# A change to a kernel

A Trainium2 kernel in raw Bass. Each change is traced through the code before it is run; then its result is given, and at the end why.

## The kernel

This version passes the check below. Parts that the changes do not touch are left out, as marked.

~~~python
from contextlib import ExitStack
import concourse.bass as bass
from concourse import mybir
F32 = mybir.dt.float32
BF16 = mybir.dt.bfloat16
F32R = mybir.dt.float32r
U32 = mybir.dt.uint32
ALU = mybir.AluOpType
ACT = mybir.ActivationFunctionType
AX_X = mybir.AxisListType.X
P = 128
NEG = -1.0e30
BIG = 3.0e38
BAND_KEYS = 362
def build(nc, t):
    x_in, out = t["x"], t["out"]
    B, C, H, W = x_in.shape
    HW = H * W
    N = B * HW
    assert C == P and W == 32 and B == 2
# ... lines 21 to 28 stand in the diff
    BUFS = 4
    D = C
    HEADS = t["L1_attn_Wqkv"].shape[1] // (3 * D)
    GROUP_AT = [0]
# ... lines 33 to 37 left out
    E = t["L1_ffn_Wr"].shape[1]
    FF = t["L1_ffn_W1"].shape[2]
    FC = FF // P
    TOPK = 2
    CAPACITY = float(-(-N * 1.25 // E))
    def segments(section, image):
        first_row = (2 * section + image) * HW
        pieces = []
        for r in range(3):
            lo, hi = GROUP_AT[r], GROUP_AT[r + 1]
# ... lines 48 to 55 left out
    with ctx:
        def sb(name, shape, dt=F32):
            return ctx.enter_context(nc.sbuf_tensor(name, shape, dt))
        def sem(name):
            return ctx.enter_context(nc.semaphore(name))
        ps = ctx.enter_context(nc.psum_tensor("ps", [P, 8 * 512], F32))
        def bank(n, lo=0, hi=512, rows=P):
            return ps[0:rows, n * 512 + lo:n * 512 + hi]
        def slot(n, lo=0, hi=1024):
            return ps[:, n * 1024 + lo:n * 1024 + hi]
        ident = sb("ident", [P, P])
        ident_b = sb("ident_b", [P, P], BF16)
# ... lines 68 to 73 stand in the diff
        conv_ws = sb("conv_ws", [P, 2, 3, C])
# ... lines 75 to 89 stand in the diff
        w2 = sb("w2", [P, E, FC, D])
        wr = sb("wr", [P, E])
        score_scale = sb("score_scale", [P, 1])
        br = sb("br", [1, E])
        xq = sb("xq", [P, N])
# ... lines 95 to 104 stand in the diff
        conv_o = conv_e[:, :, :].rearrange("p b n -> p (b n)")[:, 0:N]
        x1 = sb("x1", [P, N])
        ROWS = N // P
# ... lines 108 to 110 left out
        norm_eps = sb("norm_eps", [P, 1])
        st = sb("st", [P, 64])
        bn6 = sb("bn6", [P, 6, 6])
        table_probe = sb("table_probe", [P, 8])
        with ExitStack() as early:
            probs = early.enter_context(nc.sbuf_tensor("probs", [P, BUFS, KEYS], F32))
            probsT = early.enter_context(nc.sbuf_tensor("probsT", [P, BUFS, KEYS], F32))
            conv_q_hi = early.enter_context(nc.sbuf_tensor("conv_q_hi", [P, N], F32R))
            conv_q_lo = early.enter_context(nc.sbuf_tensor("conv_q_lo", [P, N], F32R))
        with ExitStack() as middle:
            kT_hi, kT_lo, qT_hi, qT_lo = (
                middle.enter_context(nc.sbuf_tensor(n, [P, 2, HW], F32R)) for n in ("kT_hi", "kT_lo", "qT_hi", "qT_lo"))
# ... lines 123 to 128 left out
        hid_lo = sb("hid_lo", [P, 2, FC, 512], F32R)
        w1_hi = sb("w1_hi", [P, 2, TOPK, FF], F32R)
        w1_lo = sb("w1_lo", [P, 2, TOPK, FF], F32R)
        negmax = sb("negmax", [P, BUFS])
        psums = sb("psums", [P, BUFS])
# ... lines 134 to 140 stand in the diff
        xn_hi = sb("xn_hi", [P, N], F32R)
        xn_lo = sb("xn_lo", [P, N], F32R)
        exps = sb("exps", [P, 2, HW], BF16)
# ... lines 144 to 173 left out
        top_i = sb("top_i", [P, 2, E], U32)
        b1s = sb("b1s", [P, 2, TOPK, FC])
        b2s = sb("b2s", [P, 2, TOPK])
        hid = conv_o[:, :].rearrange("p (n f c) -> p n f c", n=2, f=FC)
        tokens_out = xv[:, :, :].rearrange("p b n -> p (b n)")
# ... lines 179 to 199 stand in the diff
        vb_ps, vb_sb, vbT_ps, vbT_sb = (sem(n) for n in ("vb_ps", "vb_sb", "vbT_ps", "vbT_sb"))
        def ln_sems(k):
            return {n: sem(f"ln{k}_{n}") for n in (
                "mean", "centred", "square", "var", "sqrt", "rstd", "spread", "out")}
        LN = [ln_sems(k) for k in range(3)]
        hi_ready, k_split, q_full, q_split = (sem(n) for n in ("hi_ready", "k_split", "q_full", "q_split"))
        staged, job_ps, exp_done, tile_maxed, diag_saved = (sem(n) for n in (
            "w_head_staged", "job_ps", "exp_done", "tile_maxed", "diag_saved"))
        bq_ready = sem("bq_ready")
        a_exp, a_sum, a3_ready, aT_ps, aT_sb = (sem(n) for n in ("a_exp", "a_sum", "a3_ready", "aT_ps", "aT_sb"))
        xv_ready = sem("xv_ready")
        v_staged = [sem(f"v_staged{p}") for p in range(2)]
        ab_ps = [sem(f"ab_ps{b}") for b in range(2)]
        xs_sb = [sem(f"xs_sb{b}") for b in range(2)]
        xs_used = [sem(f"xs_used{b}") for b in range(2)]
        t1_ready, t1_beta = sem("t1_ready"), sem("t1_beta")
        mb_ready, lg_ps, r_in, r_exp = (sem(n) for n in ("mb_ready", "logits_ps", "r_in", "r_exp"))
        idx_ready, w1_ready, w2_ready = sem("idx_ready"), sem("w1_ready"), sem("w2_ready")
        h_ps, h_full, h_sb, h_lo, y_ps, u_ready = (sem(n) for n in (
            "h_ps", "h_full", "h_sb", "h_lo", "y_ps", "u_ready"))
        xn_hi_ready, xn_lo_ready = sem("xn_hi_ready"), sem("xn_lo_ready")
        out_ready = sem("out_ready")
        LN_PARTS = [((0, 1, 2, 3),), ((0, 1, 2, 3),), ((0, 1, 2), (3,))]
# ... lines 223 to 245 stand in the diff
                           ap=[list(start.ap[0]), [RUN, P // RUN], [RUN + 1, RUN]])
        THIRDS = ((0, 22, 0), (22, 43, 2), (43, 64, 1))
        def in_loop(eng, first, end, body, *tail):
            for i in range(first):
# ... lines 250 to 274 left out
        SLOTS = 4
        block = ctx.enter_context(nc.Block())
        @block.sync
# ... lines 278 to 297 stand in the diff
            sp.dma_start(wr[:, :], t["L1_ffn_Wr"]).then_inc(ffn_in, 16)
            sp.dma_start(br[:, :], t["L1_ffn_br"].rearrange("(a e) -> a e", a=1)).then_inc(ffn_in, 16)
            of = out.rearrange("b c h w -> c b (h w)")
            for n in range(4):
                sp.wait_ge(out_ready, n + 1)
                b, half = n // 2, n % 2
                sp.dma_start(of[:, b, half * 512:(half + 1) * 512],
                             conv_o[:, n * 512:(n + 1) * 512]).then_inc(out_sem, 16)
            sp.wait_ge(out_sem, 64)
        @block.gpsimd
        def _(pool):
            g = nc.gpsimd
            count = [0]
            def step(inst):
# ... lines 312 to 317 stand in the diff
            pool.wait_ge(ident_made, 1)
            g.tensor_copy(ident_b[:, :], ident[:, :]).then_inc(consts, 1)
            g.memset(ones[:, :], 1.0).then_inc(consts, 1)
            g.memset(mean_w[:, :], 1.0 / C).then_inc(consts, 1)
            gv = group_w[:, :].rearrange("p (g k) -> p g k", k=GN_SIZE)
# ... lines 323 to 332 stand in the diff
            g.affine_select(out=row_sel[:, :, :], in_=row_sel[:, :, :], compare_op=ALU.not_equal, fill=1.0,
                            base=0, pattern=[[-1, ROWS], [0, P]], channel_multiplier=1).then_inc(norm_consts, 1)
            step(g.memset(head_sel[:, :, :], 0.0))
            for part in range(3):
                inst = g.affine_select(out=head_sel[:, :, :], in_=head_sel[:, :, :], compare_op=ALU.not_equal,
                                       fill=1.0, base=-part * HEADS, pattern=[[-1, HEADS], [0, P]],
                                       channel_multiplier=1)
                if part < 2:
                    step(inst)
                else:
                    inst.then_inc(consts, 1)
# ... lines 344 to 355 stand in the diff
                src = wqkv[:, :, :, at_head(h)].rearrange("p j d o -> p j (d o)")
                g.tensor_copy(w_head[:, 0, :, :], src).then_inc(staged, 1)
                g.tensor_tensor(w_head[:, 1, :, :], src, score_scale[:, 0:1].broadcast_to([P, 3 * D])
                                .rearrange("p (j d) -> p j d", j=3), ALU.mult).then_inc(staged, 1)
            stage(0)
            pool.wait_ge(vb_sb, 1)
            for part, (src, rest) in enumerate(((vb, vb_rest), (vb_rest, vb), (vb, None))):
                for copy in range(3):
                    g.tensor_copy(vb3[:, :, part, copy, :], src[:, :, :]).then_inc(vb3_ready, 1)
# ... lines 365 to 367 left out
            def queries_remainder(b, count):
                pool.wait_ge(q_full, count * 3 + 3)
# ... lines 370 to 383 left out
                            pool.wait_ge(job_ps, PRE + h * PER_HEAD + tensor_jobs(False).index(("queries", 1, 0)) + 1)
# ... lines 385 to 401 left out
            for c in range(4):
                pool.wait_ge(xn_hi_ready, c + 1)
                at = slice(c * 512, (c + 1) * 512)
# ... lines 405 to 408 left out
            for b in range(2):
                for k in range(TOPK):
# ... lines 411 to 415 left out
                    g.tensor_tensor(w1_lo[:, b, k, :], chosen, w1_hi[:, b, k, :].bitcast(F32), ALU.subtract)\
                        .then_inc(w1_ready, 1)
        @block.scalar
# ... lines 419 to 447 stand in the diff
                a.activation(conv_q_hi[:, c * 512:(c + 1) * 512], bank(JOB_BANK["q", c]), ACT.Identity,
                             bias=conv_b[:, 0, c // 2:c // 2 + 1]).then_inc(q_sb, 1)
            def take_job(kind, c):
                if kind == "k":
# ... lines 452 to 454 left out
            act.wait_ge(cb_sb, 3)
            for kind, c in FIRST_JOBS:
                take_job(kind, c)
            for s in range(CONV_STEPS):
                n = conv_at(s, LAG_T)
                if n is not None:
                    act.wait_ge(ct_ps, n + 1)
                    a.copy(probsT[:, n % BUFS, :], bank(out_bank(n), 0, KEYS)).then_inc(ct_sb, 1)
                n = conv_at(s, 0)
                if n is not None:
                    act.wait_ge(cm_sb, n + 1)
                    a.activation(probs[:, n % BUFS, 0:BAND], probs[:, n % BUFS, 0:BAND], ACT.Exp,
                                 bias=negmax[:, n % BUFS:n % BUFS + 1], scale=-1.0,
                                 accum_out=psums[:, n % BUFS:n % BUFS + 1]).then_inc(ce_sb, 1)
                n = conv_at(s, LAG_V)
                if n is not None:
                    b, i = n // PER_IMAGE, n % PER_IMAGE
                    act.wait_ge(co_ps, n + 1)
                    if n == 0:
                        act.wait_ge(zeroed, 2)
# ... lines 475 to 480 stand in the diff
                for n in range(first, end):
                    act.wait_ge(f_T_ps, n + 1)
                    a.copy(wvT(n), bank(n)).then_inc(f_T_sb, 1)
            def take_folded(first, end):
                for n in range(first, end):
                    act.wait_ge(f_m_ps, n + 1)
                    a.copy(fold_flat[:, n * 512:(n + 1) * 512], bank(FOLD_AT[n])).then_inc(f_m_sb, 1)
            take_transposed(0, 2)
            act.wait_ge(bn_eps, 1)
            a.activation(st[:, 26:27], st[:, 26:27], ACT.Sqrt).then_inc(bn_root, 1)
# ... lines 491 to 493 left out
            for b in range(2):
                for lo, hi, _ in THIRDS:
                    a.activation(conv_e[:, b, lo * RUN:hi * RUN], conv_e[:, b, lo * RUN:hi * RUN], ACT.Relu,
                                 scale=st[:, 30:31], bias=st[:, 31:32]).then_inc(bn_relu, 1)
            take_transposed(4, FOLD_BANKS)
            def squares_of(k):
                for c in range(4):
                    act.wait_ge(LN[k]["centred"], c + 1)
                    a.activation(squares[:, c * 512:(c + 1) * 512], centred[:, c * 512:(c + 1) * 512],
                                 ACT.Square).then_inc(LN[k]["square"], 1)
# ... lines 504 to 514 left out
            def evacuate(kind, b, h, s, count):
                section = 1 if "keys" in kind else 0
                dst, bias = (kT_hi, bqkv) if section else (qT_hi, bqkv_q)
# ... lines 518 to 522 left out
                if section == 0:
                    for lo, hi, j, _ in groups(section, b):
                        a.activation(queries_full[:, lo:hi], slot(s, lo, hi), ACT.Identity,
                                     bias=bias[:, j, at_head(h)]).then_inc(q_full, 1)
# ... lines 527 to 571 left out
            def gelu(n):
                b, k = n // 4, n % 2
                act.wait_ge(w2_ready, 4 * (b * TOPK + k) + 1)
                for f in range(FC):
# ... lines 576 to 578 left out
                    a.activation(hid[:, n % 2, f, :], bank(2 * (n % 2) + f), ACT.Gelu,
                                 bias=b1s[:, b, k, f:f + 1]).then_inc(h_full, 1)
                for f in range(FC):
# ... lines 582 to 584 left out
                    a.copy(hid_hi[:, n % 2, f, :], hid[:, n % 2, f, :]).then_inc(h_sb, 1)
            def square(c):
                act.wait_ge(LN[2]["centred"], c + 1)
                a.activation(squares[:, c * 512:(c + 1) * 512], centred[:, c * 512:(c + 1) * 512],
                             ACT.Square).then_inc(LN[2]["square"], 1)
# ... lines 590 to 597 left out
            root(2, 1, 6)
        @block.tensor
# ... lines 600 to 644 stand in the diff
                project_job(*STEP_JOB[s])
            pe.wait_ge(mask_in, 16)
            pe.wait_ge(zeroed, 1)
            for s in range(CONV_STEPS):
# ... lines 649 to 670 stand in the diff
                    for k in range(3):
                        last = nc.tensor.transpose(bank(out_bank(n), k * P, (k + 1) * P),
                                                   probs[:, n % BUFS, k * P:(k + 1) * P], ident[:, :])
                    last.then_inc(ct_ps, 1)
# ... lines 675 to 688 stand in the diff
                                           ident[:, :])
                if n % 4 == 3:
                    last.then_inc(f_T_ps, 1)
            pe.wait_ge(w0_in, 16)
# ... lines 693 to 820 left out
            def values(h2):
                for p in range(2):
                    h = h2 * 2 + p
                    pe.wait_ge(v_staged[p], h2 * 2 + 2)
                    broadcast(h, p, 0)
                    if not (isinstance(h, int) and h == 0):
                        value_products(h - 1, 1 - p, 1)
                    broadcast(h, p, 1)
                    value_products(h, p, 0)
# ... lines 830 to 847 left out
            def hidden(n):
                b, half, k = n // 4, n // 2 % 2, n % 2
# ... lines 850 to 853 left out
                at = slice((n // 2) * 512, (n // 2 + 1) * 512)
                for f in range(FC):
                    of = slice(f * P, (f + 1) * P)
                    tgt = bank(2 * (n % 2) + f)
# ... lines 858 to 860 left out
            def outputs(n):
                b, half, k = n // 4, n // 2 % 2, n % 2
# ... lines 863 to 868 left out
                for f in range(FC):
                    tgt = bank(4 + c % 2)
# ... lines 871 to 899 left out
        def _(dve):
            v = nc.vector
            count = [0]
            def step(inst):
# ... lines 904 to 949 stand in the diff
                at = slice(c * 512, (c + 1) * 512)
# ... lines 951 to 960 stand in the diff
                dve.wait_ge(cx_sb, tiles)
                v.bn_stats(bn6[:, stats[0], :], conv_e[:, b, lo:hi]).then_inc(dve_step, 1)
                stats[0] += 1
                count[0] += 1
            def fold_sheared(b):
                dve.wait_ge(cx_sb, (b + 1) * PER_IMAGE)
# ... lines 967 to 973 stand in the diff
                if n is not None:
                    w = n % BUFS
                    if n >= BUFS:
                        dve.wait_ge(ct_ps, n - BUFS + 1)
                    dve.wait_ge(cs_ps, n + 1)
                    tgt = bank(score_bank(n), 0, BAND)
                    v.tensor_scalar(probs[:, w, 0:BAND], tgt, 0.0, -NEG, ALU.is_equal, ALU.mult).then_inc(cg_sb, 1)
# ... lines 981 to 985 left out
                if n is not None:
                    w = n % BUFS
                    dve.wait_ge(ce_sb, n + 1)
                    v.reciprocal(precip[:, w:w + 1], psums[:, w:w + 1]).then_inc(cr_sb, 1)
# ... lines 990 to 999 stand in the diff
                    channel_stats(0, 512, HW, PER_IMAGE)
            channel_stats(1, 256, 768, 14)
            channel_stats(1, 768, 896, 15)
            channel_stats(1, 896, HW, 16)
            fold_sheared(1)
            channel_stats(1, 0, 256, 16)
            dve.wait_ge(dve_step, count[0])
            step(v.bn_aggr(st[:, 24:26], bn6[:, :, :]))
            v.tensor_scalar(st[:, 26:27], st[:, 25:26], 1e-5, None, ALU.add).then_inc(bn_eps, 1)
            dve.wait_ge(bn_root, 1)
            step(v.reciprocal(st[:, 26:27], st[:, 26:27]))
            step(v.tensor_tensor(st[:, 30:31], st[:, 26:27], VEC["L0_conv_gamma"], ALU.mult))
            step(v.tensor_tensor(st[:, 27:28], st[:, 24:25], st[:, 30:31], ALU.mult))
            v.tensor_tensor(st[:, 31:32], VEC["L0_conv_beta"], st[:, 27:28], ALU.subtract).then_inc(bn_aff, 1)
# ... lines 1014 to 1031 left out
            def normalise(k, c, spread_bank, out_to, sums=None):
                dve.wait_ge(LN[k]["spread"], c + 1)
                at = slice(c * 512, (c + 1) * 512)
                if sums is None:
                    inst = v.tensor_tensor(out_to[:, at], centred[:, at], bank(spread_bank), ALU.mult)
                else:
                    inst = v.tensor_tensor_reduce(out=out_to[:, at], in0=bank(spread_bank), in1=centred[:, at],
# ... lines 1039 to 1048 left out
            def keys_remainder(b, h, s, count):
                dve.wait_ge(hi_ready, 6 if isinstance(count, int) and count == 0 else count * 6 + 3)
                for lo, hi, j, _ in groups(1, b):
                    inst = v.scalar_tensor_tensor(kT_lo[:, b, lo:hi], slot(s, lo, hi), bqkv[:, j, at_head(h)],
# ... lines 1053 to 1110 left out
                    v.scalar_tensor_tensor(t1[:, b * HW + r:(b + 1) * HW:3], slot(b, lo, hi), VEC["L1_attn_b0"],
                                           x1[:, b * HW + r:(b + 1) * HW:3], ALU.add, ALU.add)\
# ... lines 1113 to 1219 left out
def kernel(**inputs):
# ... lines 1221 to 1226 left out
    for name in _INS:
        a = np.ascontiguousarray(inputs[name])
        arrays[f"in_{name}"] = a
        tensors[name] = nc.dram_tensor(f"in_{name}", a.shape, mybir.dt.from_np(a.dtype), kind="ExternalInput").ap()
    tensors["out"] = nc.dram_tensor("out_0", inputs["x"].shape, F32, kind="ExternalOutput").ap()
    _, _, h, w = inputs["x"].shape
    hw = h * w
    place = np.arange(hw)
# ... lines 1235 to 1241 stand in the diff
    inside = (row >= 0) & (row < h) & (col >= 0) & (col < w)
# ... lines 1243 to 1251 stand in the diff
        "band": np.where(np.stack(pieces, axis=1), 0.0, -NEG).astype(ml_dtypes.bfloat16),
    }
    for name, a in layouts.items():
        arrays[f"laid_{name}"] = np.ascontiguousarray(a)
# ... lines 1256 to 1259 left out
~~~

## The check

Each version is built for the chip and then run in the instruction-level simulator with its race detector on. The run must end, and the outputs must be finite and agree with the reference within bounds. A version can fail by a data race, a semaphore race, a deadlock, NaN or inf, wrong values, a read of memory that it has not written, or a refusal by the build. The simulator fills memory that was never written with NaN and refuses most reads of bytes that still belong to an earlier tile.

## Change 1, to the kernel above

~~~diff
--- before.py
+++ after.py
@@ -21,8 +21,7 @@
     GN_SIZE = C // 32
     BAND = BAND_KEYS
     KEYS = 3 * P
-    BLOCKS = (HW - P + KEYS) // P
-    RING = BLOCKS * P
+    BLOCKS = HW // P
     RUN = 16
     LINES = HW // RUN
     SHEARED = HW + RUN * RUN
@@ -68,6 +67,7 @@
         ones = sb("ones", [P, P])
         mean_w = sb("mean_w", [P, P])
         group_w = sb("group_w", [P, P])
+        apart_w = sb("apart_w", [P, P])
         head_sel = sb("head_sel", [9 * HEADS, HEADS, P], BF16)
         x = sb("x", [P, N])
         conv_wT = sb("conv_wT", [P, 3, C])
@@ -75,15 +75,15 @@
         conv_b = sb("conv_b", [P, 3, 2])
         NVEC = 8
         NROWS = NVEC + E * FC + E
-        rows = sb("rows", [NROWS, P])
-        cols = sb("cols", [P, NROWS])
+        NCOLS = NROWS + 3 * HEADS
+        cols = sb("cols", [P, NCOLS])
         VEC = {n: cols[:, i:i + 1] for i, n in enumerate(
             ["L0_conv_bq", "L0_conv_bk", "L0_conv_bv", "L0_conv_gamma", "L0_conv_beta",
              "L1_attn_b0", "L1_ffn_gamma", "L1_ffn_beta"])}
         b1_all = cols[:, NVEC:NVEC + E * FC].rearrange("p (e f) -> p e f", f=FC)
         b2_all = cols[:, NVEC + E * FC:NROWS]
+        bqkv = cols[:, NROWS:NCOLS].rearrange("p (j h) -> p j h", j=3)
         wqkv = sb("wqkv", [P, 3, D, HEADS])
-        bqkv = sb("bqkv", [P, 3, HEADS])
         bqkv_q = sb("bqkv_q", [P, 3, HEADS])
         w0 = sb("w0", [P, HEADS, D])
         w1 = sb("w1", [P, E, FF])
@@ -95,10 +95,9 @@
         centred = xq
         with ExitStack() as conv_only:
             conv_k_hi, conv_k_lo = (
-                conv_only.enter_context(nc.sbuf_tensor(n, [P, 2, RING], F32R)) for n in ("conv_k_hi", "conv_k_lo"))
+                conv_only.enter_context(nc.sbuf_tensor(n, [P, 2, HW], F32R)) for n in ("conv_k_hi", "conv_k_lo"))
         squares = sb("squares", [P, N])
         xn = sb("xn", [P, N])
-        sb("rest_of_conv_k", [P, 4 * (RING - HW)])
         queries_full = xq[:, 0:HW]
         vtok = sb("vtok", [P, 2, BLOCKS, C])
         conv_e = sb("conv_e", [P, 2, SHEARED])
@@ -134,7 +133,7 @@
         precip = sb("precip", [P, BUFS])
         w_head = sb("w_head", [P, 2, 3, D])
         with ExitStack() as key_input:
-            xk = key_input.enter_context(nc.sbuf_tensor("xk", [P, 2, RING], F32))
+            xk = key_input.enter_context(nc.sbuf_tensor("xk", [P, 2, HW], F32))
         fold = sb("fold", [P, HEADS, 3, D])
         with ExitStack() as conv_mask:
             band = conv_mask.enter_context(nc.sbuf_tensor("band_sb", [P, PER_IMAGE, BAND], BF16))
@@ -179,21 +178,21 @@
         xq_in, xk_in = ([sem(f"{n}_landed{b}") for b in range(2)] for n in ("xq", "xk"))
         x_in_sem = sem("x_landed")
         mask_in = sem("mask_landed")
-        conv_w_in, rows_in, wqkv_in, w0_in, ffn_in = (sem(n) for n in (
-            "conv_w_landed", "rows_landed", "wqkv_landed", "w0_landed", "ffn_landed"))
+        conv_w_in, cols_in, wqkv_in, w0_in, ffn_in = (sem(n) for n in (
+            "conv_w_landed", "cols_landed", "wqkv_landed", "w0_landed", "ffn_landed"))
         out_sem = sem("out_stored")
         consts, ident_made = sem("consts"), sem("ident_made")
         pool_step, dve_step = sem("pool_step"), sem("dve_step")
-        gn_stats, gn_mean, gn_q, gn_var, gn_aff = (sem(n) for n in (
-            "gn_stats", "gn_mean", "gn_q", "gn_var", "gn_aff"))
+        gn_stats, gn_apart, gn_square, gn_var, gn_root, gn_rstd = (sem(n) for n in (
+            "gn_stats", "gn_apart", "gn_square", "gn_var", "gn_root", "gn_rstd"))
         ws_ready = [sem(f"ws_ready{b}") for b in range(2)]
-        cols_ps, cols_sb, cb_ps, cb_sb = (sem(n) for n in ("cols_ps", "cols_sb", "cb_ps", "cb_sb"))
+        cb_ps, cb_sb = (sem(n) for n in ("cb_ps", "cb_sb"))
         k_ps, k_sb, k_lo_sb, q_ps, q_sb, q_lo_sb, v_ps, v_sb = (sem(n) for n in (
             "k_ps", "k_sb", "k_lo_sb", "q_ps", "q_sb", "q_lo_sb", "v_ps", "v_sb"))
         zeroed, folded = sem("zeroed"), sem("folded")
         cs_ps, cg_sb, cm_sb, ce_sb, cr_sb, cn_sb, ct_ps, ct_sb, co_ps, cx_sb = (
             sem(n) for n in ("cs_ps", "cg_sb", "cm_sb", "ce_sb", "cr_sb", "cn_sb", "ct_ps", "ct_sb", "co_ps", "cx_sb"))
-        gn_eps, gn_root, bn_eps, bn_root = (sem(n) for n in ("gn_eps", "gn_root", "bn_eps", "bn_root"))
+        bn_eps, bn_root = (sem(n) for n in ("bn_eps", "bn_root"))
         bn_aff, bn_relu, x1_ready = sem("bn_aff"), sem("bn_relu"), sem("x1_ready")
         f_T_ps, f_T_sb, f_m_ps, f_m_sb = (sem(n) for n in ("fold_T_ps", "fold_T_sb", "fold_m_ps", "fold_m_sb"))
         vb3_ready, norm_consts = sem("vb3_ready"), sem("norm_consts")
@@ -223,23 +222,23 @@
         CONV_TILES = N // P
         LAG_T, LAG_V = 2, 3
         CONV_STEPS = CONV_TILES + LAG_V
-        K_CHUNKS, V_CHUNKS = -(-RING // 512), -(-BLOCKS // 4)
+        CHUNKS = HW // 512
         def score_bank(n):
             return n % 3
         def out_bank(n):
             return 3 + n % 3
         def conv_at(step, lag):
             return step - lag if 0 <= step - lag < CONV_TILES else None
-        def k_chunk(c):
-            lo = c % K_CHUNKS * 512
-            return c // K_CHUNKS, lo, min(lo + 512, RING)
-        def v_chunk(c):
-            lo = c % V_CHUNKS * 4
-            return c // V_CHUNKS, lo, min(lo + 4, BLOCKS)
-        FIRST_JOBS = (("k", 0), ("q", 0), ("k", 1), ("v", 0))
-        STEP_JOB = dict(enumerate((("q", 1), ("v", 1), ("k", 2), ("v", 2), ("k", 3), ("q", 2), ("k", 4), ("v", 3),
-                                   ("q", 3), ("v", 4), ("k", 5), ("v", 5))))
-        JOB_BANK = dict(zip(FIRST_JOBS, (6, 7, 5, 4))) | {job: 6 + s % 2 for s, job in STEP_JOB.items()}
+        def of_chunk(c):
+            return c // CHUNKS, c % CHUNKS * 512
+        def shift_at(b, j):
+            return bank((j - 1) % 3, 0, 1) if b == 0 else bank(4, j, j + 1)
+        FIRST_JOBS = (("k", 0), ("q", 0), ("k", 1))
+        STEP_JOB = {0: ("v", 0), 1: ("q", 1), 2: ("v", 1), 4: ("k", 2), 5: ("q", 2), 6: ("k", 3), 7: ("v", 2),
+                    9: ("q", 3), 10: ("v", 3)}
+        STEP_OF = {job: s for s, job in STEP_JOB.items()}
+        JOB_BANK = dict(zip(FIRST_JOBS, (6, 7, 5))) | {job: 6 + n % 2 for n, job in enumerate(STEP_JOB.values())}
+        PREVIOUS_IN_BANK = dict(zip(STEP_JOB.values(), FIRST_JOBS[:2] + tuple(STEP_JOB.values())))
         def sheared(b, i):
             start = conv_e[:, b, i * P:i * P + P]
             return bass.AP(tensor=start.tensor, offset=start.offset,
@@ -278,20 +277,12 @@
         def _(sp):
             for b in range(2):
                 sp.dma_start(xq[:, b * HW:(b + 1) * HW], t["x_queries"][:, b, :]).then_inc(xq_in[b], 16)
-            sp.dma_start(xk[:, 0, :], t["x_keys"][:, 0, :]).then_inc(xk_in[0], 16)
-            sp.dma_start(band[:, :, :], t["band"]).then_inc(mask_in, 16)
-            sp.dma_start(xk[:, 1, :], t["x_keys"][:, 1, :]).then_inc(xk_in[1], 16)
-            for i in range(0, NVEC, 2):
-                n = list(VEC)[i]
-                sp.dma_start(rows[i:i + 1, :], t[n].rearrange("(a c) -> a c", a=1)).then_inc(rows_in, 16)
-            sp.dma_start(bqkv[:, :, :],
-                         t["L1_attn_bqkv"].rearrange("(j d h) -> d j h", j=3, h=HEADS)).then_inc(wqkv_in, 16)
-            sp.wait_ge(conv_w_in, 16)
-            sp.wait_ge(rows_in, 16 * (NVEC + 2))
+                sp.dma_start(xk[:, b, :], t["x_keys"][:, b, :]).then_inc(xk_in[b], 16)
+            sp.wait_ge(xq_in[1], 16)
+            sp.dma_start(wqkv[:, :, :, :],
+                         t["L1_attn_Wqkv"].rearrange("c (j d h) -> c j d h", j=3, h=HEADS)).then_inc(wqkv_in, 16)
             sp.dma_start(x[:, :].rearrange("p (b n) -> p b n", b=2), x_in.rearrange("b c h w -> c b (h w)"))\
                 .then_inc(x_in_sem, 16)
-            sp.dma_start(wqkv[:, :, :, :],
-                         t["L1_attn_Wqkv"].rearrange("c (j d h) -> c j d h", j=3, h=HEADS)).then_inc(wqkv_in, 16)
             sp.dma_start(w1[:, :, :], t["L1_ffn_W1"].rearrange("e c f -> c e f")).then_inc(ffn_in, 16)
             sp.dma_start(w2[:, :, :, :],
                          t["L1_ffn_W2"].rearrange("e (g f) c -> f e g c", f=P)).then_inc(ffn_in, 16)
@@ -312,6 +303,7 @@
                 inst.then_inc(pool_step, 1)
                 count[0] += 1
                 pool.wait_ge(pool_step, count[0])
+            g.memset(norm_eps[:, :], 1e-5).then_inc(norm_consts, 1)
             step(g.memset(ident[:, :], 0.0))
             g.affine_select(out=ident[:, :], in_=ident[:, :], compare_op=ALU.not_equal, fill=1.0, base=0,
                             pattern=[[-1, P]], channel_multiplier=1).then_inc(ident_made, 1)
@@ -323,10 +315,9 @@
             step(g.memset(group_w[:, :], 1.0 / GN_SIZE))
             step(g.affine_select(out=gv, in_=gv, compare_op=ALU.is_ge, fill=0.0, base=0,
                                  pattern=[[-GN_SIZE, C // GN_SIZE], [0, GN_SIZE]], channel_multiplier=1))
-            g.affine_select(out=gv, in_=gv, compare_op=ALU.is_ge, fill=0.0, base=GN_SIZE - 1,
-                            pattern=[[GN_SIZE, C // GN_SIZE], [0, GN_SIZE]], channel_multiplier=-1)\
-                .then_inc(consts, 1)
-            g.memset(norm_eps[:, :], 1e-5).then_inc(norm_consts, 1)
+            step(g.affine_select(out=gv, in_=gv, compare_op=ALU.is_ge, fill=0.0, base=GN_SIZE - 1,
+                                 pattern=[[GN_SIZE, C // GN_SIZE], [0, GN_SIZE]], channel_multiplier=-1))
+            g.tensor_tensor(apart_w[:, :], ident[:, :], group_w[:, :], ALU.subtract).then_inc(consts, 1)
             step(g.memset(mean_window[:, :], 0.0))
             g.memset(mean_window[:, ROWS - 1:ROWS], 1.0 / C).then_inc(norm_consts, 1)
             step(g.memset(row_sel[:, :, :], 0.0))
@@ -344,12 +335,13 @@
             g.memset(probs[:, :, BAND:KEYS], 0.0).then_inc(zeroed, 1)
             g.memset(conv_e[:, :, :], 0.0).then_inc(zeroed, 1)
             pool.wait_ge(conv_w_in, 16)
-            pool.wait_ge(gn_aff, 1)
+            pool.wait_ge(gn_rstd, 4)
             g.tensor_scalar(conv_ws[:, 1, 1:3, :], conv_wT[:, 1:3, :], st[:, 23:24], 1.0, ALU.mult, ALU.mult)\
                 .then_inc(ws_ready[1], 1)
             g.tensor_scalar(conv_ws[:, 1, 0, :], conv_wT[:, 0, :], st[:, 23:24], -1.0, ALU.mult, ALU.mult)\
                 .then_inc(ws_ready[1], 1)
-            pool.wait_ge(wqkv_in, 32)
+            pool.wait_ge(cols_in, 16)
+            pool.wait_ge(wqkv_in, 16)
             step(g.memset(score_scale[:, :], SCORE_SCALE))
             g.tensor_scalar(bqkv_q[:, :, :], bqkv[:, :, :], SCORE_SCALE, None, ALU.mult).then_inc(bq_ready, 1)
             def stage(h):
@@ -419,29 +411,31 @@
         def _(act):
             a = nc.scalar
             act.dma_start(conv_wT[:, :, :], t["conv_wT"]).then_inc(conv_w_in, 16)
-            act.dma_start(rows[NVEC:NVEC + E * FC, :],
-                          t["L1_ffn_b1"].rearrange("e (g f) -> (e g) f", f=P)).then_inc(rows_in, 16)
-            act.dma_start(rows[NVEC + E * FC:NROWS, :], t["L1_ffn_b2"]).then_inc(rows_in, 16)
-            for i in range(1, NVEC, 2):
-                n = list(VEC)[i]
-                act.dma_start(rows[i:i + 1, :], t[n].rearrange("(a c) -> a c", a=1)).then_inc(rows_in, 16)
+            act.dma_start(cols[:, :], t["columns"]).then_inc(cols_in, 16)
+            act.dma_start(band[:, :, :], t["band"]).then_inc(mask_in, 16)
+            act.wait_ge(mask_in, 16)
             act.dma_start(w0[:, :, :], t["L1_attn_W0"].rearrange("(d h) c -> d h c", h=HEADS)).then_inc(w0_in, 16)
             probes = [0]
             def load_table(function):
                 n = probes[0]
                 probes[0] += 1
                 a.activation(table_probe[:, n:n + 1], ones[:, 0:1], function)
-            act.wait_ge(consts, 4)
+            act.wait_ge(consts, 2)
             load_table(ACT.Sqrt)
-            act.wait_ge(cols_ps, 1)
-            a.copy(cols[:, :], bank(1, 0, NROWS)).then_inc(cols_sb, 1)
-            act.wait_ge(gn_eps, 1)
-            a.activation(st[:, 22:24], st[:, 22:24], ACT.Sqrt).then_inc(gn_root, 1)
+            def group_root(b):
+                act.wait_ge(gn_apart, b + 1)
+                a.activation(st[:, 16 + b:17 + b], bank(5 - 2 * b, 1, 2), ACT.Square).then_inc(gn_square, 1)
+                act.wait_ge(gn_var, b + 1)
+                a.activation(st[:, 20 + b:21 + b], bank(3 + b, 2, 3), ACT.Sqrt, bias=norm_eps[:, :])\
+                    .then_inc(gn_root, 1)
+            act.wait_ge(norm_consts, 1)
+            group_root(0)
+            group_root(1)
             load_table(ACT.Exp)
             def take_keys(c):
-                b, lo, hi = k_chunk(c)
+                b, lo = of_chunk(c)
                 act.wait_ge(k_ps, c + 1)
-                a.activation(conv_k_hi[:, b, lo:hi], bank(JOB_BANK["k", c], 0, hi - lo), ACT.Identity,
+                a.activation(conv_k_hi[:, b, lo:lo + 512], bank(JOB_BANK["k", c]), ACT.Identity,
                              bias=conv_b[:, 1, b:b + 1]).then_inc(k_sb, 1)
             def take_queries(c):
                 act.wait_ge(q_ps, c + 1)
@@ -475,6 +469,8 @@
                     a.activation(sheared(b, i), bank(out_bank(n), KEYS, 512).rearrange("p (j r) -> p j r", r=RUN),
                                  ACT.Identity, bias=conv_b[:, 2, b:b + 1]).then_inc(cx_sb, 1)
                 if s in STEP_JOB:
+                    if STEP_JOB[s] == ("k", CHUNKS):
+                        act.wait_ge(cb_sb, 6)
                     take_job(*STEP_JOB[s])
             load_table(ACT.Sqrt)
             def take_transposed(first, end):
@@ -600,45 +596,57 @@
         def _(pe):
             mm = nc.tensor.matmul
             pe.wait_ge(ident_made, 1)
-            pe.wait_ge(rows_in, 16 * (NVEC + 2))
-            nc.tensor.transpose(bank(1, 0, NROWS), rows[:, :], ident[0:NROWS, 0:NROWS]).then_inc(cols_ps, 1)
             pe.wait_ge(consts, 4)
-            pe.wait_ge(gn_stats, 1)
-            mm(bank(2, 0, 2), group_w[:, :], st[:, 0:2], start=True, stop=True).then_inc(gn_mean, 1)
-            pe.wait_ge(gn_q, 1)
-            mm(bank(3, 0, 2), group_w[:, :], st[:, 8:10], start=True, stop=True).then_inc(gn_var, 1)
+            def group_apart(b):
+                pe.wait_ge(gn_stats, b + 1)
+                mm(bank(5 - 2 * b, 1, 2), apart_w[:, :], st[:, 4 + 2 * b:5 + 2 * b], start=True, stop=True)
+                mm(bank(5 - 2 * b, 0, 1), group_w[:, :], st[:, 4 + 2 * b:5 + 2 * b], start=True, stop=True)
+                mm(bank(3 + b, 2, 3), group_w[:, :], st[:, 5 + 2 * b:6 + 2 * b], start=True, stop=False)\
+                    .then_inc(gn_apart, 1)
+            def group_variance(b):
+                pe.wait_ge(gn_square, b + 1)
+                mm(bank(3 + b, 2, 3), group_w[:, :], st[:, 16 + b:17 + b], start=False, stop=True)\
+                    .then_inc(gn_var, 1)
+            def mean_shift(b, j):
+                mm(shift_at(b, j), conv_ws[:, b, j, :], st[:, 18 + b:19 + b],
+                   start=True, stop=True).then_inc(cb_ps, 1)
+            group_apart(0)
+            group_variance(0)
             pe.wait_ge(conv_w_in, 16)
-            pe.wait_ge(gn_aff, 1)
-            for j in range(3):
-                last = mm(bank(0, 2 * j, 2 * j + 2), conv_wT[:, j, :], st[:, 19:21], start=True, stop=True)
-            last.then_inc(cb_ps, 1)
             def project_job(kind, c):
                 to = JOB_BANK[kind, c]
                 if kind == "v":
-                    b, lo, hi = v_chunk(c)
-                    for k in range(lo, hi):
-                        last = mm(bank(to, (k - lo) * P, (k - lo + 1) * P), xk[:, b, k * P:(k + 1) * P],
+                    b, lo = of_chunk(c)
+                    for k in range(4):
+                        last = mm(bank(to, k * P, (k + 1) * P), xk[:, b, lo + k * P:lo + (k + 1) * P],
                                   conv_ws[:, b, 2, :], start=True, stop=True)
                     last.then_inc(v_ps, 1)
                 elif kind == "k":
-                    b, lo, hi = k_chunk(c)
-                    mm(bank(to, 0, hi - lo), conv_ws[:, b, 1, :], xk[:, b, lo:hi], start=True, stop=True)\
+                    b, lo = of_chunk(c)
+                    mm(bank(to), conv_ws[:, b, 1, :], xk[:, b, lo:lo + 512], start=True, stop=True)\
                         .then_inc(k_ps, 1)
                 else:
                     mm(bank(to), conv_ws[:, c // 2, 0, :], xq[:, c * 512:(c + 1) * 512], start=True, stop=True)\
                         .then_inc(q_ps, 1)
             def taken(kind, c):
                 pe.wait_ge({"k": k_lo_sb, "q": q_lo_sb, "v": v_sb}[kind], c + 1)
+            pe.wait_ge(ws_ready[0], 1)
+            mean_shift(0, 1)
+            pe.wait_ge(xk_in[0], 16)
+            project_job("k", 0)
             pe.wait_ge(ws_ready[0], 2)
-            pe.wait_ge(xk_in[0], 16)
-            pe.wait_ge(xq_in[0], 16)
-            for kind, c in FIRST_JOBS:
-                project_job(kind, c)
+            mean_shift(0, 0)
+            project_job("q", 0)
+            project_job("k", 1)
+            pe.wait_ge(ws_ready[0], 3)
+            mean_shift(0, 2)
+            group_apart(1)
+            group_variance(1)
             def step_job(s):
                 if s not in STEP_JOB:
                     return
-                taken(*(FIRST_JOBS[s] if s < 2 else STEP_JOB[s - 2]))
-                if STEP_JOB[s] == ("k", K_CHUNKS):
+                taken(*PREVIOUS_IN_BANK[STEP_JOB[s]])
+                if STEP_JOB[s] == ("k", CHUNKS):
                     pe.wait_ge(ws_ready[1], 2)
                     pe.wait_ge(xk_in[1], 16)
                     pe.wait_ge(xq_in[1], 16)
@@ -649,22 +657,29 @@
                 n = conv_at(s, 0)
                 if n is not None:
                     b, i = n // PER_IMAGE, n % PER_IMAGE
-                    taken("k", K_CHUNKS * b + (i * P + BAND - 1) // 512)
-                    taken("q", 2 * b + i // 4)
+                    taken("k", CHUNKS * b + min((i * P + BAND - 1) // 512, CHUNKS - 1))
+                    taken("q", CHUNKS * b + i // 4)
                     if n >= 3:
                         pe.wait_ge(cm_sb, n - 2)
-                    tgt = bank(score_bank(n), 0, BAND)
-                    q_at, k_at = slice(n * P, (n + 1) * P), slice(i * P, i * P + BAND)
-                    mm(tgt, conv_q_hi[:, q_at], conv_k_hi[:, b, k_at], start=True, stop=False)
-                    mm(tgt, conv_q_hi[:, q_at], conv_k_lo[:, b, k_at], start=False, stop=False)
-                    mm(tgt, conv_q_lo[:, q_at], conv_k_hi[:, b, k_at], start=False, stop=False)
-                    mm(tgt, ident_b[:, :], band[:, i, :], start=False, stop=True).then_inc(cs_ps, 1)
+                    q_at = slice(n * P, (n + 1) * P)
+                    first, split = i * P, min(BAND, HW - i * P)
+                    mm(bank(score_bank(n), 0, BAND), ident_b[:, :], band[:, i, :], start=True, stop=False,
+                       skip_group_check=True)
+                    for queries, keys in ((conv_q_hi, conv_k_hi), (conv_q_hi, conv_k_lo), (conv_q_lo, conv_k_hi)):
+                        for lo, hi, key in ((0, split, first), (split, BAND, 0)):
+                            if lo < hi:
+                                last = mm(bank(score_bank(n), lo, hi), queries[:, q_at],
+                                          keys[:, b, key:key + hi - lo], start=False,
+                                          stop=queries is conv_q_lo, skip_group_check=True)
+                    last.then_inc(cs_ps, 1)
                 n = conv_at(s, LAG_T)
                 if n is not None:
                     if n >= 3:
                         pe.wait_ge(cx_sb, n - 2)
+                    if n == 0:
+                        pe.wait_ge(cb_sb, 3)
                     if n == 1:
-                        taken("v", 0)
+                        pe.wait_ge(cb_sb, 6)
                     if n == 2:
                         taken("k", 1)
                     pe.wait_ge(cn_sb, n + 1)
@@ -675,14 +690,18 @@
                 n = conv_at(s, LAG_V)
                 if n is not None:
                     b, i = n // PER_IMAGE, n % PER_IMAGE
-                    taken("v", V_CHUNKS * b + (i + 2) // 4)
+                    taken("v", CHUNKS * b + min((i + 2) // 4, CHUNKS - 1))
                     pe.wait_ge(ct_sb, n + 1)
                     for k in range(3):
-                        last = mm(bank(out_bank(n), KEYS, 512), vtok[:, b, i + k, :],
+                        last = mm(bank(out_bank(n), KEYS, 512), vtok[:, b, (i + k) % BLOCKS, :],
                                   probsT[:, n % BUFS, k * P:(k + 1) * P], start=(k == 0), stop=(k == 2))
                     last.then_inc(co_ps, 1)
                 step_job(s)
-            pe.wait_ge(wqkv_in, 32)
+                if s == 0:
+                    pe.wait_ge(ws_ready[1], 2)
+                    for j in (1, 0, 2):
+                        mean_shift(1, j)
+            pe.wait_ge(wqkv_in, 16)
             pe.wait_ge(cx_sb, N // P)
             for n in range(3 * HEADS):
                 last = nc.tensor.transpose(bank(n // 4, n % 4 * D, (n % 4 + 1) * D), wqkv[:, n % 3, :, n // 3],
@@ -904,46 +923,48 @@
                 inst.then_inc(dve_step, 1)
                 count[0] += 1
                 dve.wait_ge(dve_step, count[0])
-            for b in range(2):
+            def image_stats(b):
                 dve.wait_ge(xq_in[b], 16)
-                v.bn_stats(bn6[:, 2 * b, :], xq[:, b * HW:b * HW + 512]).then_inc(dve_step, 1)
-                v.bn_stats(bn6[:, 2 * b + 1, :], xq[:, b * HW + 512:(b + 1) * HW]).then_inc(dve_step, 1)
+                for half in range(2):
+                    at = b * HW + half * 512
+                    v.bn_stats(bn6[:, 2 * b + half, :], xq[:, at:at + 512]).then_inc(dve_step, 1)
                 count[0] += 2
-            dve.wait_ge(dve_step, count[0])
-            mv = st[:, 4:8].rearrange("p (b k) -> p b k", k=2)
-            for b in range(2):
-                v.bn_aggr(mv[:, b, :], bn6[:, 2 * b:2 * b + 2, :]).then_inc(dve_step, 1)
-            count[0] += 2
-            dve.wait_ge(dve_step, count[0])
-            v.tensor_copy(st[:, 0:2], mv[:, :, 0]).then_inc(gn_stats, 1)
-            v.tensor_copy(st[:, 2:4], mv[:, :, 1]).then_inc(gn_stats, 1)
-            dve.wait_ge(gn_mean, 1)
-            dve.wait_ge(gn_stats, 2)
-            step(v.tensor_copy(st[:, 16:18], bank(2, 0, 2)))
-            step(v.tensor_tensor(st[:, 10:12], st[:, 0:2], st[:, 16:18], ALU.subtract))
-            step(v.tensor_tensor(st[:, 12:14], st[:, 10:12], st[:, 10:12], ALU.mult))
-            v.tensor_tensor(st[:, 8:10], st[:, 12:14], st[:, 2:4], ALU.add).then_inc(gn_q, 1)
-            dve.wait_ge(gn_var, 1)
-            v.tensor_scalar(st[:, 22:24], bank(3, 0, 2), 1e-5, None, ALU.add).then_inc(gn_eps, 1)
-            dve.wait_ge(gn_root, 1)
-            step(v.reciprocal(st[:, 22:24], st[:, 22:24]))
-            v.scalar_tensor_tensor(st[:, 19:21], st[:, 16:18], -1.0, st[:, 22:24], ALU.mult, ALU.mult).then_inc(gn_aff, 1)
+                dve.wait_ge(dve_step, count[0])
+                v.bn_aggr(st[:, 4 + 2 * b:6 + 2 * b], bn6[:, 2 * b:2 * b + 2, :]).then_inc(gn_stats, 1)
+            def image_rstd(b):
+                dve.wait_ge(gn_var, b + 1)
+                v.tensor_copy(st[:, 18 + b:19 + b], bank(5 - 2 * b, 0, 1)).then_inc(gn_rstd, 1)
+                dve.wait_ge(gn_root, b + 1)
+                v.reciprocal(st[:, 22 + b:23 + b], st[:, 20 + b:21 + b]).then_inc(gn_rstd, 1)
+            def shift_bias(b, j):
+                dve.wait_ge(cb_ps, (1, 0, 2).index(j) + 1 if b == 0 else 6)
+                if j == 0:
+                    inst = v.tensor_scalar(conv_b[:, 0, b:b + 1], shift_at(b, 0), VEC["L0_conv_bq"], -1.0,
+                                           ALU.add, ALU.mult)
+                else:
+                    inst = v.tensor_scalar(conv_b[:, j, b:b + 1], shift_at(b, j), -1.0,
+                                           VEC[("L0_conv_bq", "L0_conv_bk", "L0_conv_bv")[j]], ALU.mult, ALU.add)
+                inst.then_inc(cb_sb, 1)
+            image_stats(0)
+            image_rstd(0)
+            dve.wait_ge(gn_rstd, 2)
             dve.wait_ge(conv_w_in, 16)
-            v.tensor_scalar(conv_ws[:, 0, 1:3, :], conv_wT[:, 1:3, :], st[:, 22:23], None, ALU.mult)\
-                .then_inc(ws_ready[0], 1)
-            v.tensor_scalar(conv_ws[:, 0, 0, :], conv_wT[:, 0, :], st[:, 22:23], -1.0, ALU.mult, ALU.mult)\
-                .then_inc(ws_ready[0], 1)
-            dve.wait_ge(cols_sb, 1)
-            dve.wait_ge(cb_ps, 1)
-            v.tensor_scalar(conv_b[:, 0, :], bank(0, 0, 2), VEC["L0_conv_bq"], -1.0, ALU.add, ALU.mult).then_inc(cb_sb, 1)
-            v.tensor_scalar(conv_b[:, 1, :], bank(0, 2, 4), VEC["L0_conv_bk"], None, ALU.add).then_inc(cb_sb, 1)
-            v.tensor_scalar(conv_b[:, 2, :], bank(0, 4, 6), VEC["L0_conv_bv"], None, ALU.add).then_inc(cb_sb, 1)
+            for j, sign in ((1, 1.0), (0, -1.0), (2, 1.0)):
+                v.tensor_scalar(conv_ws[:, 0, j, :], conv_wT[:, j, :], st[:, 22:23], sign, ALU.mult, ALU.mult)\
+                    .then_inc(ws_ready[0], 1)
+            dve.wait_ge(cols_in, 16)
+            shift_bias(0, 1)
+            shift_bias(0, 0)
+            image_stats(1)
+            shift_bias(0, 2)
+            image_rstd(1)
             dve.wait_ge(cb_sb, 3)
             def keys_lo(c):
-                b, lo, hi = k_chunk(c)
+                b, lo = of_chunk(c)
                 dve.wait_ge(k_sb, c + 1)
-                v.scalar_tensor_tensor(conv_k_lo[:, b, lo:hi], bank(JOB_BANK["k", c], 0, hi - lo),
-                                       conv_b[:, 1, b:b + 1], conv_k_hi[:, b, lo:hi].bitcast(F32),
+                at = slice(lo, lo + 512)
+                v.scalar_tensor_tensor(conv_k_lo[:, b, at], bank(JOB_BANK["k", c]),
+                                       conv_b[:, 1, b:b + 1], conv_k_hi[:, b, at].bitcast(F32),
                                        ALU.add, ALU.subtract).then_inc(k_lo_sb, 1)
             def queries_lo(c):
                 dve.wait_ge(q_sb, c + 1)
@@ -951,10 +972,10 @@
                 v.scalar_tensor_tensor(conv_q_lo[:, at], bank(JOB_BANK["q", c]), conv_b[:, 0, c // 2:c // 2 + 1],
                                        conv_q_hi[:, at].bitcast(F32), ALU.add, ALU.subtract).then_inc(q_lo_sb, 1)
             def values_of(c):
-                b, lo, hi = v_chunk(c)
+                b, lo = c // CHUNKS, c % CHUNKS * 4
                 dve.wait_ge(v_ps, c + 1)
-                v.tensor_copy(vtok[:, b, lo:hi, :].rearrange("p n c -> p (n c)"),
-                              bank(JOB_BANK["v", c], 0, (hi - lo) * P)).then_inc(v_sb, 1)
+                v.tensor_copy(vtok[:, b, lo:lo + 4, :].rearrange("p n c -> p (n c)"), bank(JOB_BANK["v", c]))\
+                    .then_inc(v_sb, 1)
             take_job = {"k": keys_lo, "q": queries_lo, "v": values_of}
             stats = [0]
             def channel_stats(b, lo, hi, tiles):
@@ -967,7 +988,7 @@
                 v.tensor_tensor(conv_e[:, b, 0:SHEARED - HW], conv_e[:, b, 0:SHEARED - HW], conv_e[:, b, HW:SHEARED],
                                 ALU.add).then_inc(folded, 1)
                 dve.wait_ge(folded, b + 1)
-            for kind, c in FIRST_JOBS[:3]:
+            for kind, c in FIRST_JOBS:
                 take_job[kind](c)
             for s in range(CONV_STEPS):
                 n = conv_at(s, 0)
@@ -990,10 +1011,12 @@
                     dve.wait_ge(cr_sb, n + 1)
                     v.tensor_scalar(probs[:, w, 0:BAND], probs[:, w, 0:BAND], precip[:, w:w + 1], None, ALU.mult)\
                         .then_inc(cn_sb, 1)
-                if s == 0:
-                    take_job["v"](0)
-                if s in STEP_JOB:
-                    take_job[STEP_JOB[s][0]](STEP_JOB[s][1])
+                if s == 1:
+                    for j in (1, 0, 2):
+                        shift_bias(1, j)
+                    dve.wait_ge(cb_sb, 6)
+                if s - 1 in STEP_JOB:
+                    take_job[STEP_JOB[s - 1][0]](STEP_JOB[s - 1][1])
                 if s == PER_IMAGE + LAG_V:
                     fold_sheared(0)
                     channel_stats(0, 0, 512, PER_IMAGE)
@@ -1235,7 +1258,7 @@
     of_query = (48 * (place // 16) + 49 * (place % 16)) % hw
     turned = np.empty(hw, dtype=np.int64)
     turned[-21 * 49 * place % hw] = place
-    of_key = turned[(342 + np.arange(10 * 128)) % hw]
+    of_key = turned[(342 + np.arange(hw)) % hw]
     pair = np.arange(hw * 49)
     row = pair // 49 // w + pair % 49 // 7 - 3
     col = pair // 49 % w + pair % 49 % 7 - 3
@@ -1243,9 +1266,15 @@
     near = np.zeros((hw, hw), dtype=bool)
     near[pair[inside] % hw, (row * w + col)[inside]] = True
     near = near[of_query]
-    pieces = [near[i * 128:(i + 1) * 128, of_key[i * 128:i * 128 + BAND_KEYS]] for i in range(hw // 128)]
+    pieces = [near[i * 128:(i + 1) * 128, of_key[(i * 128 + np.arange(BAND_KEYS)) % hw]] for i in range(hw // 128)]
     assert sum(piece.sum() for piece in pieces) == near.sum() == inside.sum()
+    heads = inputs["L1_attn_Wqkv"].shape[1] // (3 * 128)
+    vectors = [inputs[n][None] for n in ("L0_conv_bq", "L0_conv_bk", "L0_conv_bv", "L0_conv_gamma", "L0_conv_beta",
+                                         "L1_attn_b0", "L1_ffn_gamma", "L1_ffn_beta")]
+    vectors += [inputs["L1_ffn_b1"].reshape(-1, 128), inputs["L1_ffn_b2"],
+                inputs["L1_attn_bqkv"].reshape(3, 128, heads).transpose(0, 2, 1).reshape(-1, 128)]
     layouts = {
+        "columns": np.concatenate(vectors).T,
         "x_queries": inputs["x"].reshape(2, 128, hw)[:, :, of_query].transpose(1, 0, 2),
         "x_keys": inputs["x"].reshape(2, 128, hw)[:, :, of_key].transpose(1, 0, 2),
         "conv_wT": np.stack([inputs[f"L0_conv_{n}"].T for n in ("wq", "wk", "wv")], axis=1),
~~~

### Trace

1. Hunks in order.
- RING goes; BLOCKS = 8; `conv_k_hi/lo` and `xk` shrink to HW; the pad `rest_of_conv_k` goes.
- New `apart_w`; `rows` goes; `cols` widens to NCOLS, `bqkv` becomes a view of it.
- Semaphores: `cols_in`, `gn_apart`, `gn_square`, `gn_rstd` new; `cols_ps`, `cols_sb`, `gn_aff`, `gn_eps` gone.
- `of_chunk`, `shift_at` (banks 2, 0, 1 for b=0; bank 4 for b=1), new job tables.
- Sync and scalar DMA lists reordered; waits on `conv_w_in` and `rows_in` leave sync.
- Pool: `norm_eps` first, `apart_w`, waits `gn_rstd` 4, `cols_in`.
- Scalar: `consts` 2, `group_root` (banks 5, 3, 4), wait `cb_sb` 6.
- Tensor: group statistics, `mean_shift`, split score matmuls, wrapped `vtok`.
- Vector: per-image statistics, `shift_bias`, jobs taken one step later.
- Host: `columns`, wrapped keys.

2. Constants. `consts` counts ident_b 1, ones 2, mean_w 3, apart_w 4, head_sel 5. Scalar's `consts, 2` covers `ones`; tensor's `consts, 4` covers `apart_w`, whose `group_w` input is now a `step`. Does pool see `ident`? `pool.wait_ge(ident_made, 1)` precedes it. `norm_eps` is the first `norm_consts` increment, so the wait for 1 fits; the total is unchanged.

3. Image 0 statistics. `group_apart(0)` writes bank 5 columns 1 and 0, then bank 3 column 2 with the increment. The Trainium skill, "PSUM — Partial Sum Buffer", states that matmuls complete in program order, so `gn_apart` 1 covers all three. The second `start=True` clears bits, not data; column 1 survives. Scalar squares bank 5 (`gn_square` 1); tensor accumulates into bank 3 (`gn_var` 1), no other matmul touching bank 3 between. Could vector's copy of bank 5 collide with the Square? It waits `gn_var` 1, which follows `gn_square` 1. The Sqrt reads bank 3 meanwhile, a different bank.

4. Image 1 statistics. `group_apart(1)` writes bank 3 columns 1, 0 and bank 4 column 2. Is scalar's Sqrt of bank 3 done? `gn_root` 1, reciprocal, `gn_rstd` 2, `ws_ready[0]`, which tensor waited on. `project_job("k", 1)` overwrites bank 5 under the same chain; `gn_rstd` 2 includes the copy. In `image_rstd(1)` vector reads bank 3 after `gn_var` 2 and scalar reads bank 4. Separate banks again.

5. Arithmetic. shift = conv_ws·mean. For j=1, 2 the bias is −W·rstd·mean + b, as before. For j=0 the weights carry −1, so shift is −W·rstd·mean, and (shift + bq)·−1 equals the old expression. Variance is group(var) + group((mean − groupmean)²), with eps as the Sqrt bias. It matches.

6. `cb_ps` and `cb_sb`. Tensor order for b=0: j=1 (bank 0, count 1), j=0 (bank 2, count 2), j=2 (bank 1, count 3); `shift_bias` waits 1, 2, 3 alike. `st[:, 18]` is covered by `gn_rstd` 2. Score n=0 writes bank 0 after `taken("k", 0)`; `keys_lo(0)` follows `dve.wait_ge(cb_sb, 3)`, so the three reads are complete. `VEC` reads follow `cols_in`. For b=1, three writes to bank 4, vector waits 6, so no read overlaps a write. Is scalar's Sqrt of bank 4 finished? `gn_root` 2, `gn_rstd` 4, pool, `ws_ready[1]` 2. The transpose n=1 into bank 4 waits `cb_sb` 6. The transpose n=0 into bank 3: its printed wait `cb_sb` 3 does not cover `image_rstd(1)`'s copy, but tensor's step-0 wait `ws_ready[1]` 2 does.

7. Deadlock at the start? Vector: `shift_bias(0, 0)` needs `cb_ps` 2, given after `ws_ready[0]` 2 and `xk_in[0]`. `image_stats(1)` then frees `group_apart(1)`. Scalar runs `group_root(1)` before `cb_sb` 3, which needs `cb_ps` 3, issued earlier. Pool reaches `gn_rstd` 4 after giving `zeroed`. No cycle.

8. Job banks. v0:6, q1:7, v1:6, k2:7, q2:6, k3:7, v2:6, q3:7, v3:6. PREVIOUS_IN_BANK: v0←k0, q1←q0, v1←v0, k2←q1, q2←v1, k3←k2, v2←q2, q3←k3, v3←v2, each the same bank. Vector takes the job of step s−1 at step s. Producer against consumer:
- q1 issued at step 1, scores n=4 at step 4. Vector takes it at step 2.
- v0 needed at step 2's `step_job` and step 3; vector takes it at step 1, after `shift_bias(1, ·)`, whose matmuls come at tensor step 0.
- v1 issued step 2, needed for i=2 at step 5.
- k2 step 4, q2 step 5, needed at step 8; k3 issued step 6, taken at vector step 7, needed for i=2 at step 10.
- q3 issued step 9 waits k3; needed step 12. v2 needed step 11; v3 issued 10, taken 11, needed 13.
From the other engines vector step s needs only `cs_ps` s+1 and work of earlier steps, so tensor never waits on a later step. For image 1 `conv_b`, scalar waits `cb_sb` 6 before k2, q2 and the b=1 evacuations.

9. Score split. i=0..5: split 362 (i=5: 640+362 = 1002). i=6: split 256, tail 256..362 from keys 0..106; i=7: split 128, tail of 234. These match the host `% hw`. The band matmul with `start=True` writes all 362 columns, setting their bits, so later pieces accumulate. `vtok` blocks (i+k)%8 wrap alike; `taken` is capped at the last chunk, covering chunk 0. F32R widths are all even. `mask_in` is waited before the loop.

10. Aliasing. Freed ExitStack space is reused. `conv_k` (now 16 KiB) is exactly `squares` plus `xn`, so the pad's removal is consistent. `xk` shrinks from 10 KiB to 8 KiB, overlaid by `fold` (HEADS·1536 bytes), then `band_sb`. If HEADS were 5 or fewer, `band_sb` would overlap `xk`; it would already have overlapped the larger `xk`. HEADS is not printed. The tensors under later aliases keep their relative offsets after `fold`.

11. Removed sync waits. `x`, `wqkv`, `w1`, `w2` are plain allocations, so the removed `conv_w_in`/`rows_in` waits ordered bandwidth only. `wqkv_in` now has one DMA; both printed waits became 16. `cols_in` reaches scalar through `cb_sb` 3 (vector waited it first) and tensor through the same. Any further waits on these lie in left-out lines.

12. Same-engine neighbours on vector. `bn_aggr` follows a `dve_step` wait; image 1 uses `bn6` rows 2, 3. Does `channel_stats` overwriting `bn6` rows race the aggregates? `gn_stats` 2 leads through tensor to `gn_var` 2, which vector waited on. `queries_lo(c)` for image 1 follows `dve.wait_ge(cb_sb, 6)`. `xq` image 0 for q0 is covered through `ws_ready[0]`.

13. Legality. One-column fp32 matmul outputs and moving operands; the Trainium skill does not say these are refused, and its limit is 512 columns. `tensor_scalar` mixing an immediate and a pointer takes one PSUM input. Pool touches SBUF only. The band matmul opens a group that partial-range matmuls continue, with `skip_group_check=True` given.

14. No certain fault was found. The riskiest new access is `mean_shift(1, j)` into bank 4 after scalar's Sqrt read, closed by `pe.wait_ge(ws_ready[1], 2)`, with the later transpose closed by `pe.wait_ge(cb_sb, 6)`. Residual risk lies in left-out lines and the handling of the split group. The version should pass.

Verdict before the run: it passes the check (chance of passing: 77 in 100).

### Result

The version passed the check. It also gave the right result on a Trainium2 chip.

## Why change 1 passed

A near version failed with a data race:

~~~text
PsumBankConflict: PSUM bank conflict (core 0): Activation READ(ps) and the earlier DVE READ(ps) both use PSUM bank 3, partitions 0-31, and nothing orders them: the earlier instruction is DVE instruction #4 and engine Activation is only synchronized with DVE instructions through #3.
Prior Instruction I-2454 : DVE TensorCopy wait:S[gn_var]>=1 out=[dt.float32@st_set+18:[[64, 128], [1, 1]]] in=[dt.float32@ps_set+1537:[[4096, 128], [1, 1]]]  update:S[gn_rstd]++1
[cut]
~~~

From that version to this one:

~~~diff
--- before.py
+++ after.py
@@ -425,5 +425,5 @@
             def group_root(b):
                 act.wait_ge(gn_apart, b + 1)
-                a.activation(st[:, 16 + b:17 + b], bank(3 + b, 0, 1), ACT.Square).then_inc(gn_square, 1)
+                a.activation(st[:, 16 + b:17 + b], bank(5 - 2 * b, 1, 2), ACT.Square).then_inc(gn_square, 1)
                 act.wait_ge(gn_var, b + 1)
                 a.activation(st[:, 20 + b:21 + b], bank(3 + b, 2, 3), ACT.Sqrt, bias=norm_eps[:, :])\
@@ -600,6 +600,6 @@
             def group_apart(b):
                 pe.wait_ge(gn_stats, b + 1)
-                mm(bank(3 + b, 0, 1), apart_w[:, :], st[:, 4 + 2 * b:5 + 2 * b], start=True, stop=True)
-                mm(bank(3 + b, 1, 2), group_w[:, :], st[:, 4 + 2 * b:5 + 2 * b], start=True, stop=True)
+                mm(bank(5 - 2 * b, 1, 2), apart_w[:, :], st[:, 4 + 2 * b:5 + 2 * b], start=True, stop=True)
+                mm(bank(5 - 2 * b, 0, 1), group_w[:, :], st[:, 4 + 2 * b:5 + 2 * b], start=True, stop=True)
                 mm(bank(3 + b, 2, 3), group_w[:, :], st[:, 5 + 2 * b:6 + 2 * b], start=True, stop=False)\
                     .then_inc(gn_apart, 1)
@@ -664,5 +664,6 @@
                     q_at = slice(n * P, (n + 1) * P)
                     first, split = i * P, min(BAND, HW - i * P)
-                    mm(bank(score_bank(n), 0, BAND), ident_b[:, :], band[:, i, :], start=True, stop=False)
+                    mm(bank(score_bank(n), 0, BAND), ident_b[:, :], band[:, i, :], start=True, stop=False,
+                       skip_group_check=True)
                     for queries, keys in ((conv_q_hi, conv_k_hi), (conv_q_hi, conv_k_lo), (conv_q_lo, conv_k_hi)):
                         for lo, hi, key in ((0, split, first), (split, BAND, 0)):
@@ -933,5 +934,5 @@
             def image_rstd(b):
                 dve.wait_ge(gn_var, b + 1)
-                v.tensor_copy(st[:, 18 + b:19 + b], bank(3 + b, 1, 2)).then_inc(gn_rstd, 1)
+                v.tensor_copy(st[:, 18 + b:19 + b], bank(5 - 2 * b, 0, 1)).then_inc(gn_rstd, 1)
                 dve.wait_ge(gn_root, b + 1)
                 v.reciprocal(st[:, 22 + b:23 + b], st[:, 20 + b:21 + b]).then_inc(gn_rstd, 1)
~~~

The weakest place was the PSUM banks of the new group statistics. After the `group_variance` matmul, two engines are released by the same count. Scalar runs `act.wait_ge(gn_var, b + 1)` and reads `bank(3 + b, 2, 3)` for the Sqrt. Vector runs `dve.wait_ge(gn_var, b + 1)` and copies the group mean. Nothing orders the two reads.

The Trainium skill, "PSUM — Partial Sum Buffer", states that two engines on one bank and quadrant at once collide, read against read and at disjoint columns included. The message agrees.

The near version copied from `bank(3 + b, 1, 2)`. Its message names I-2454, the TensorCopy waiting on `gn_var`, at `ps_set+1537`, which is 3·512 + 1: bank 3, column 1. The Activation instruction is cut from the message, but the printed lines leave only the image 0 Sqrt: the Square completes before `gn_var` rises, and Activation is said to be synchronized only through DVE instruction #3, the `bn_aggr` just before the copy.

This version puts the mean in `bank(5 - 2 * b, 0, 1)`: bank 5 against the Sqrt's bank 3 for image 0, bank 3 against bank 4 for image 1. The Square shares the mean's bank, but `pe.wait_ge(gn_square, b + 1)` puts it before `gn_var`. The reuse of banks 5 and 3 follows `ws_ready[0]`, which lies behind `gn_rstd` 2.

The trace in hindsight. The forecast was right. Steps 3 and 4 decided it: they found vector's mean copy and scalar's Sqrt in different banks for both images. Step 14 ranked `mean_shift(1, j)` into bank 4 as riskiest; the near version broke at the copy and Sqrt pair instead.

Steps 10 and 11 rested on left-out lines and on the unprinted HEADS, and step 10's overlap argument was a guess about the allocator. The result settles those for the checker, and shows that the build accepts one-column fp32 matmuls and the split score group of step 13. The near version lacks `skip_group_check=True` on the band matmul and still reached the race detector, so the build does not refuse the group without it there; whether the simulator's run would accept it is not shown.

To carry over: when one semaphore count releases two engines that both read PSUM, work out each read's bank for every loop index; different columns of one bank and quadrant do not separate them, so the banks or the quadrants must differ or one read must be ordered after the other.
